# DLRM tower: clock warm-up matmuls on TensorE, a different spread of the gathered-pack transposes, and a reordered schedule for the MLP layers and the last two tiles

A Trainium2 kernel in raw Bass, reviewed for correctness before it was run.

## The reference

~~~python
import numpy as np
import jax
import jax.numpy as jnp
def _softmax(x, axis=-1):
    return jax.nn.softmax(x, axis=axis)
def _gelu(x):
    return jax.nn.gelu(x, approximate=True)
def _silu(x):
    return jax.nn.silu(x)
def _sigmoid(x):
    return jax.nn.sigmoid(x)
def _layernorm(x, axis=-1, eps=1e-05):
    m = jnp.mean(x, axis=axis, keepdims=True)
    v = jnp.var(x, axis=axis, keepdims=True)
    return (x - m) / jnp.sqrt(v + eps)
def _scatter_add(tgt, idx, src, axis=0):
    return tgt.at[idx].add(src)
def _segment_sum(src, seg, n):
    return jax.ops.segment_sum(src, seg, n)
kernel_name = 'mk_dlrm_tower_d1_rec_r8_acc687'
def setup_inputs(seed: int=0):
    np.random.seed(seed)
    _w = jnp.asarray
    def _rec_inputs():
        import jax
        import jax.numpy as jnp
        _tk = jax.random.key(seed)
        ids = jnp.stack([jax.random.randint(jax.random.fold_in(_tk, 200 + f), (512,), 0, v, jnp.int32) for f, v in enumerate([1000, 1250, 1000, 12500, 1000, 1250, 125000, 1250, 1250, 1000, 1250, 1250, 1250, 12500, 1000, 1000, 1000, 1250, 1000, 12500, 1250, 1250, 12500, 1250, 1250, 1000])], axis=1)
        tbl_0 = 0.05 * jax.random.normal(jax.random.fold_in(_tk, 500 + 0), (1000, 128), jnp.float32)
        tbl_1 = 0.05 * jax.random.normal(jax.random.fold_in(_tk, 500 + 1), (1250, 128), jnp.float32)
        tbl_2 = 0.05 * jax.random.normal(jax.random.fold_in(_tk, 500 + 2), (1000, 128), jnp.float32)
        tbl_3 = 0.05 * jax.random.normal(jax.random.fold_in(_tk, 500 + 3), (12500, 128), jnp.float32)
        tbl_4 = 0.05 * jax.random.normal(jax.random.fold_in(_tk, 500 + 4), (1000, 128), jnp.float32)
        tbl_5 = 0.05 * jax.random.normal(jax.random.fold_in(_tk, 500 + 5), (1250, 128), jnp.float32)
        tbl_6 = 0.05 * jax.random.normal(jax.random.fold_in(_tk, 500 + 6), (125000, 128), jnp.float32)
        tbl_7 = 0.05 * jax.random.normal(jax.random.fold_in(_tk, 500 + 7), (1250, 128), jnp.float32)
        tbl_8 = 0.05 * jax.random.normal(jax.random.fold_in(_tk, 500 + 8), (1250, 128), jnp.float32)
        tbl_9 = 0.05 * jax.random.normal(jax.random.fold_in(_tk, 500 + 9), (1000, 128), jnp.float32)
        tbl_10 = 0.05 * jax.random.normal(jax.random.fold_in(_tk, 500 + 10), (1250, 128), jnp.float32)
        tbl_11 = 0.05 * jax.random.normal(jax.random.fold_in(_tk, 500 + 11), (1250, 128), jnp.float32)
        tbl_12 = 0.05 * jax.random.normal(jax.random.fold_in(_tk, 500 + 12), (1250, 128), jnp.float32)
        tbl_13 = 0.05 * jax.random.normal(jax.random.fold_in(_tk, 500 + 13), (12500, 128), jnp.float32)
        tbl_14 = 0.05 * jax.random.normal(jax.random.fold_in(_tk, 500 + 14), (1000, 128), jnp.float32)
        tbl_15 = 0.05 * jax.random.normal(jax.random.fold_in(_tk, 500 + 15), (1000, 128), jnp.float32)
        tbl_16 = 0.05 * jax.random.normal(jax.random.fold_in(_tk, 500 + 16), (1000, 128), jnp.float32)
        tbl_17 = 0.05 * jax.random.normal(jax.random.fold_in(_tk, 500 + 17), (1250, 128), jnp.float32)
        tbl_18 = 0.05 * jax.random.normal(jax.random.fold_in(_tk, 500 + 18), (1000, 128), jnp.float32)
        tbl_19 = 0.05 * jax.random.normal(jax.random.fold_in(_tk, 500 + 19), (12500, 128), jnp.float32)
        tbl_20 = 0.05 * jax.random.normal(jax.random.fold_in(_tk, 500 + 20), (1250, 128), jnp.float32)
        tbl_21 = 0.05 * jax.random.normal(jax.random.fold_in(_tk, 500 + 21), (1250, 128), jnp.float32)
        tbl_22 = 0.05 * jax.random.normal(jax.random.fold_in(_tk, 500 + 22), (12500, 128), jnp.float32)
        tbl_23 = 0.05 * jax.random.normal(jax.random.fold_in(_tk, 500 + 23), (1250, 128), jnp.float32)
        tbl_24 = 0.05 * jax.random.normal(jax.random.fold_in(_tk, 500 + 24), (1250, 128), jnp.float32)
        tbl_25 = 0.05 * jax.random.normal(jax.random.fold_in(_tk, 500 + 25), (1000, 128), jnp.float32)
        _rk = jax.random.fold_in(_tk, 7)
        r_dense_x = -0.000514642 + 1.00011 * jax.random.normal(jax.random.fold_in(_rk, 101), (512, 128), jnp.float32)
        W_top1 = 0.0456912 * jax.random.normal(jax.random.fold_in(_tk, 801), (479, 512), jnp.float32)
        W_top2 = 0.0441942 * jax.random.normal(jax.random.fold_in(_tk, 802), (512, 256), jnp.float32)
        W_top3 = 0.0625 * jax.random.normal(jax.random.fold_in(_tk, 803), (256, 1), jnp.float32)
        b_top1 = jnp.zeros((512,), jnp.float32)
        b_top2 = jnp.zeros((256,), jnp.float32)
        return (r_dense_x, ids, tbl_0, tbl_1, tbl_2, tbl_3, tbl_4, tbl_5, tbl_6, tbl_7, tbl_8, tbl_9, tbl_10, tbl_11, tbl_12, tbl_13, tbl_14, tbl_15, tbl_16, tbl_17, tbl_18, tbl_19, tbl_20, tbl_21, tbl_22, tbl_23, tbl_24, tbl_25, W_top1, b_top1, W_top2, b_top2, W_top3)
    r_dense_x, ids, tbl_0, tbl_1, tbl_2, tbl_3, tbl_4, tbl_5, tbl_6, tbl_7, tbl_8, tbl_9, tbl_10, tbl_11, tbl_12, tbl_13, tbl_14, tbl_15, tbl_16, tbl_17, tbl_18, tbl_19, tbl_20, tbl_21, tbl_22, tbl_23, tbl_24, tbl_25, W_top1, b_top1, W_top2, b_top2, W_top3 = _rec_inputs()
    def _L0_rec_setup():
        import jax, jax.numpy as jnp
        import numpy as np
        F = 26
        D = 128
        B = 2048
        _TRIU_I, _TRIU_J = np.triu_indices(F + 1, k=1)
        _TRIU_I = jnp.asarray(_TRIU_I)
        _TRIU_J = jnp.asarray(_TRIU_J)
        key = jax.random.key(seed)
        k1, k2 = jax.random.split(key)
        sparse_x = jax.random.normal(k1, (B, F, D), dtype=jnp.float32)
        dense_x = jax.random.normal(k2, (B, D), dtype=jnp.float32)
        return {'sparse_x': sparse_x, 'dense_x': dense_x}
    _L0_rec_all = _L0_rec_setup()
    _L0_rec_in = {k: v for k, v in _L0_rec_all.items() if k in ()}
    del _L0_rec_all
    return {'r_dense_x': r_dense_x, 'ids': ids, 'tbl_0': tbl_0, 'tbl_1': tbl_1, 'tbl_2': tbl_2, 'tbl_3': tbl_3, 'tbl_4': tbl_4, 'tbl_5': tbl_5, 'tbl_6': tbl_6, 'tbl_7': tbl_7, 'tbl_8': tbl_8, 'tbl_9': tbl_9, 'tbl_10': tbl_10, 'tbl_11': tbl_11, 'tbl_12': tbl_12, 'tbl_13': tbl_13, 'tbl_14': tbl_14, 'tbl_15': tbl_15, 'tbl_16': tbl_16, 'tbl_17': tbl_17, 'tbl_18': tbl_18, 'tbl_19': tbl_19, 'tbl_20': tbl_20, 'tbl_21': tbl_21, 'tbl_22': tbl_22, 'tbl_23': tbl_23, 'tbl_24': tbl_24, 'tbl_25': tbl_25, 'W_top1': W_top1, 'b_top1': b_top1, 'W_top2': W_top2, 'b_top2': b_top2, 'W_top3': W_top3}
def reference(r_dense_x, ids, tbl_0, tbl_1, tbl_2, tbl_3, tbl_4, tbl_5, tbl_6, tbl_7, tbl_8, tbl_9, tbl_10, tbl_11, tbl_12, tbl_13, tbl_14, tbl_15, tbl_16, tbl_17, tbl_18, tbl_19, tbl_20, tbl_21, tbl_22, tbl_23, tbl_24, tbl_25, W_top1, b_top1, W_top2, b_top2, W_top3):
    import jax
    import jax.numpy as jnp
    def _L0_rec_ref(sparse_x, dense_x):
        import jax, jax.numpy as jnp
        import numpy as np
        F = 26
        D = 128
        B = 2048
        _TRIU_I, _TRIU_J = np.triu_indices(F + 1, k=1)
        _TRIU_I = jnp.asarray(_TRIU_I)
        _TRIU_J = jnp.asarray(_TRIU_J)
        combined = jnp.concatenate([sparse_x, dense_x[:, None, :]], axis=1)
        interact = jnp.einsum('bfd,bgd->bfg', combined, combined)
        return interact[:, _TRIU_I, _TRIU_J]
    e = jnp.stack([tbl_0[ids[:, 0]], tbl_1[ids[:, 1]], tbl_2[ids[:, 2]], tbl_3[ids[:, 3]], tbl_4[ids[:, 4]], tbl_5[ids[:, 5]], tbl_6[ids[:, 6]], tbl_7[ids[:, 7]], tbl_8[ids[:, 8]], tbl_9[ids[:, 9]], tbl_10[ids[:, 10]], tbl_11[ids[:, 11]], tbl_12[ids[:, 12]], tbl_13[ids[:, 13]], tbl_14[ids[:, 14]], tbl_15[ids[:, 15]], tbl_16[ids[:, 16]], tbl_17[ids[:, 17]], tbl_18[ids[:, 18]], tbl_19[ids[:, 19]], tbl_20[ids[:, 20]], tbl_21[ids[:, 21]], tbl_22[ids[:, 22]], tbl_23[ids[:, 23]], tbl_24[ids[:, 24]], tbl_25[ids[:, 25]]], axis=1)
    z = _L0_rec_ref(e, r_dense_x)
    z = z.reshape(z.shape[0], -1)
    h = jnp.concatenate([z, r_dense_x], axis=1)
    h = jnp.maximum(h @ W_top1 + b_top1, 0.0)
    h = jnp.maximum(h @ W_top2 + b_top2, 0.0)
    y = h @ W_top3
    return y
_drawn_inputs = setup_inputs
def setup_inputs(seed=0):
    import zlib
    import numpy as np
    out = dict(_drawn_inputs(seed))
    spreads = {'b_top1': (0.0, 0.1), 'b_top2': (0.0, 0.1)}
    factors = {}
    for name, (base, spread) in spreads.items():
        noise = np.random.default_rng([zlib.crc32(name.encode()), seed]).standard_normal(out[name].shape)
        drawn = base * np.exp(spread * noise) if base else spread * noise
        out[name] = jnp.asarray(drawn.astype(out[name].dtype))
    for name, factor in factors.items():
        out[name] = (out[name] * factor).astype(out[name].dtype)
    return out
~~~

## The kernel before

This version passed the check below.

~~~python
from contextlib import ExitStack
import concourse.bass as bass
from concourse import mybir
from concourse.alu_op_type import AluOpType as ALU
F32 = mybir.dt.float32
F32R = mybir.dt.float32r
I32 = mybir.dt.int32
ACT = mybir.ActivationFunctionType
P = 128
BATCH, DIM = 512, 128
FEATS = 26
SLOTS = FEATS + 1
HID1, HID2 = 512, 256
PAIRS = SLOTS * (SLOTS - 1) // 2
ROWS = [1000, 1250, 1000, 12500, 1000, 1250, 125000, 1250, 1250, 1000, 1250, 1250, 1250,
        12500, 1000, 1000, 1000, 1250, 1000, 12500, 1250, 1250, 12500, 1250, 1250, 1000]
NUM_SELECTED = 9
SELECTED = sorted(range(FEATS), key=lambda f: (ROWS[f], f))[:NUM_SELECTED]
GATHERED = [f for f in range(FEATS) if f not in SELECTED]
FEATURE_OF = SELECTED + GATHERED + [FEATS]
TABLE_PARTS = 125
SPRAY = 112
MAX_CHUNKS = max(ROWS[f] for f in SELECTED) // TABLE_PARTS
TILES = BATCH // P
QUAD = 32
PER_GROUP = P // QUAD
GROUPS = P // PER_GROUP
COLS = SLOTS - 1
BANK = 512
GROUPS_PER_BANK = 4
GROUPS_PER_SET = 8
SETS = GROUPS // GROUPS_PER_SET
PACK = 4
PACKS = -(-len(GATHERED) // PACK)
LOW = SLOTS // 2
RECT = LOW * (SLOTS - LOW)
PAIR_CHUNKS = [(k, min(P, PAIRS - k)) for k in range(0, PAIRS, P)]
K1 = len(PAIR_CHUNKS) + 1
M1, M2 = HID1 // P, HID2 // P
def pair_order():
    order = [(i, j) for j in range(LOW, SLOTS) for i in range(LOW)]
    for m in range(1, SLOTS - LOW):
        if m < LOW:
            order += [(i, m) for i in range(m)]
        order += [(LOW + i, LOW + m) for i in range(m)]
    return order
def first_layer_rows():
    rows = []
    for s, u in pair_order():
        i, j = sorted((FEATURE_OF[s], FEATURE_OF[u]))
        rows.append(i * SLOTS - i * (i + 1) // 2 + j - i - 1)
    return rows + list(range(PAIRS, PAIRS + DIM))
EARLY = [[], [], [0], [1], [2], [3], [4, 5], [6, 7], [8]]
NUM_EARLY = sum(map(len, EARLY))
def dlrm_kernel(nc, x_t, ids, ids_t, tables, w1, w2, small, y):
    chunks = [ROWS[f] // TABLE_PARTS for f in SELECTED]
    onehots_before = [sum(chunks[:k]) for k in range(NUM_SELECTED + 1)]
    RAW, SPLIT = 3, 2
    IDS = 3
    with ExitStack() as ctx:
        def sb(name, shape, dt=F32):
            return ctx.enter_context(nc.sbuf_tensor(name, shape, dt))
        def ps(name, shape):
            return ctx.enter_context(nc.psum_tensor(name, shape, F32))
        def sem(name):
            return ctx.enter_context(nc.semaphore(name))
        ident = sb("ident", [P, P])
        row_of = sb("row_of", [P, 2, MAX_CHUNKS])
        ids_sb = sb("ids_sb", [P, TILES, FEATS], I32)
        ids_row = sb("ids_row", [P, IDS, BATCH], I32)
        raw = sb("raw", [P, RAW, MAX_CHUNKS, DIM])
        high = sb("high", [P, SPLIT, MAX_CHUNKS, DIM], F32R)
        low = sb("low", [P, SPLIT, MAX_CHUNKS, DIM], F32R)
        hot = sb("hot", [P, SPLIT, MAX_CHUNKS, BATCH], F32R)
        gathered = sb("gathered", [P, TILES, len(GATHERED), DIM])
        vecs = sb("vecs", [DIM, TILES, GROUPS, PER_GROUP, QUAD])
        xt_sb = sb("xt_sb", [DIM, BATCH])
        inter = sb("inter", [P, 2, COLS, GROUPS])
        square_room = sb("square_room", [P, (COLS + LOW + 1) * QUAD])
        square = square_room[:, 0:COLS * QUAD].rearrange("p (j i) -> p j i", i=QUAD)
        packed = sb("packed", [P, 2, PAIRS])
        pairs_t = sb("pairs_t", [P, 2, len(PAIR_CHUNKS), P])
        h1 = sb("h1", [P, M1, P])
        h2 = sb("h2", [P, M2, P])
        w1_sb = sb("w1_sb", [P, K1, HID1])
        w2_sb = sb("w2_sb", [P, M1, HID2])
        small_sb = sb("small_sb", [P, M1 + 2 * M2])
        b1_sb, b2_sb, w3_sb = small_sb[:, 0:M1], small_sb[:, M1:M1 + M2], small_sb[:, M1 + M2:]
        y_sb = sb("y_sb", [1, BATCH])
        ps_embed = ps("ps_embed", [P, 2, BANK])
        ps_trans = ps("ps_trans", [P, 2, BANK])
        ps_inter = ps("ps_inter", [P, 2, 2, BANK])
        ps_h1 = [[ps_embed[:, 0, m * P:(m + 1) * P] for m in range(M1)]] * (TILES - 1) + [
            [ps_inter[:, m // 2, m % 2, 0:P] for m in range(M1)]]
        ps_h2 = ps_embed[:, 1, 0:M2 * P].rearrange("p (m b) -> p m b", m=M2)
        ps_y = ps_embed[0:1, 1, M2 * P:M2 * P + P]
        ids_loaded = sem("ids_loaded")
        x_loaded = sem("x_loaded")
        weights_loaded = sem("weights_loaded")
        table_loaded = [sem(f"table_loaded{i}") for i in range(RAW)]
        ids_row_loaded = [sem(f"ids_row_loaded{i}") for i in range(IDS)]
        pack_gathered = [sem(f"pack_gathered{i}") for i in range(TILES * PACKS)]
        consts_ready = sem("consts_ready")
        pads_zeroed = sem("pads_zeroed")
        high_ready = sem("high_ready")
        low_ready = sem("low_ready")
        hot_ready = sem("hot_ready")
        embed_ready = sem("embed_ready")
        embed_stored = sem("embed_stored")
        dense_stored = sem("dense_stored")
        trans_ready = sem("trans_ready")
        trans_stored = sem("trans_stored")
        inter_ready = sem("inter_ready")
        inter_stored_dve = sem("inter_stored_dve")
        inter_stored_act = sem("inter_stored_act")
        squared = sem("squared")
        pairs_packed = sem("pairs_packed")
        h1_ready = sem("h1_ready")
        h1_stored = sem("h1_stored")
        h2_ready = sem("h2_ready")
        h2_stored = sem("h2_stored")
        y_ready = sem("y_ready")
        y_copied = sem("y_copied")
        y_written = sem("y_written")
        block = ctx.enter_context(nc.Block())
        def pack_features(n):
            t, g = divmod(n, PACKS)
            return t, g * PACK, min((g + 1) * PACK, len(GATHERED))
        def late_packs(t):
            if t + 1 >= TILES:
                return []
            return [n for n in range((t + 1) * PACKS, (t + 2) * PACKS) if n >= NUM_EARLY]
        def first_packs():
            return [n for n in range(PACKS) if n >= NUM_EARLY]
        def slot_of_all(s):
            return vecs[:, :, :, :, s].rearrange("d t g r -> d t r g")
        def by_group(columns):
            return columns.rearrange("p (t r g) -> p t r g", t=TILES, g=GROUPS)
        def inter_block(t, s, r):
            n = t * SETS + s
            q = slice(r * QUAD, (r + 1) * QUAD)
            out = inter[q, t % 2, :, s * GROUPS_PER_SET:(s + 1) * GROUPS_PER_SET].rearrange(
                "p j (a g) -> p a g j", a=2)
            src = ps_inter[q, n % 2, :, 0:GROUPS_PER_BANK * PER_GROUP * COLS].rearrange(
                "p a (g r j) -> p a g r j", g=GROUPS_PER_BANK, r=PER_GROUP)[:, :, :, r]
            return out, src
        @block.sync
        def _(sp):
            def load_table(k):
                f, c = SELECTED[k], chunks[k]
                if k >= RAW:
                    sp.wait_ge(low_ready, k - RAW + 1)
                src = tables[f].rearrange("(p c) d -> p c d", c=c)
                sp.dma_start(raw[0:SPRAY, k % RAW, 0:c], src[0:SPRAY]).then_inc(table_loaded[k % RAW], 16)
                sp.dma_start(raw[SPRAY:TABLE_PARTS, k % RAW, 0:c],
                             src[SPRAY:TABLE_PARTS]).then_inc(table_loaded[k % RAW], 16)
            def load_ids_row(k):
                if k >= IDS:
                    sp.wait_ge(hot_ready, onehots_before[k - IDS + 1])
                f = SELECTED[k]
                sp.dma_start(ids_row[:, k % IDS], ids_t[f:f + 1, :].broadcast_to([P, BATCH])
                             ).then_inc(ids_row_loaded[k % IDS], 16)
            sp.dma_start(ids_sb[:], ids.rearrange("(t p) f -> p t f", p=P)).then_inc(ids_loaded, 16)
            for k in range(2):
                load_ids_row(k)
                load_table(k)
            sp.dma_start(xt_sb[:], x_t).then_inc(x_loaded, 16)
            for k in range(2, 4):
                load_ids_row(k)
                load_table(k)
            for c, (k0, n) in enumerate(PAIR_CHUNKS):
                sp.dma_start(w1_sb[0:n, c], w1[k0:k0 + n]).then_inc(weights_loaded, 16)
            sp.dma_start(w1_sb[:, K1 - 1], w1[PAIRS:PAIRS + DIM]).then_inc(weights_loaded, 16)
            sp.dma_start(w2_sb[:], w2.rearrange("(c p) n -> p c n", p=P)).then_inc(weights_loaded, 16)
            sp.dma_start(small_sb[:], small).then_inc(weights_loaded, 16)
            for k in range(4, NUM_SELECTED):
                load_ids_row(k)
                load_table(k)
            sp.wait_ge(y_copied, TILES)
            sp.dma_start(y, y_sb[:]).then_inc(y_written, 16)
            sp.wait_ge(y_written, 16)
        WEIGHT_DMAS = len(PAIR_CHUNKS) + 3
        @block.gpsimd
        def _(pool):
            def gather(n):
                t, f0, f1 = pack_features(n)
                for f in range(f0, f1):
                    table = tables[GATHERED[f]]
                    nc.gpsimd.indirect_dma_start(
                        gathered[:, t, f], None, table,
                        bass.IndirectOffsetOnAxis(ids_sb[:, t, GATHERED[f]:GATHERED[f] + 1], 0),
                    ).then_inc(pack_gathered[n], 16)
            for kind, c in enumerate(sorted(set(chunks))):
                nc.gpsimd.iota(row_of[:, kind, 0:c], [[1, c]], base=0, channel_multiplier=c,
                               allow_small_or_imprecise_dtypes=True).then_inc(consts_ready, 1)
            nc.gpsimd.memset(ident[:], 1.0).then_inc(consts_ready, 1)
            pool.wait_ge(consts_ready, len(set(chunks)) + 1)
            nc.gpsimd.affine_select(ident[:], ident[:], pattern=[[-1, P]], compare_op=ALU.is_equal,
                                    fill=0.0, base=0, channel_multiplier=1).then_inc(consts_ready, 1)
            pool.wait_ge(ids_loaded, 16)
            for n in range(TILES * PACKS):
                gather(n)
        NUM_CONSTS = len(set(chunks)) + 2
        @block.tensor
        def _(pe):
            trans_uses = [0]
            def trans_bank():
                n = trans_uses[0]
                trans_uses[0] += 1
                if n >= 2:
                    pe.wait_ge(trans_stored, n - 1)
                return ps_trans[:, n % 2, :].rearrange("p (f b) -> p f b", b=P)
            def transpose_pack(n):
                t, f0, f1 = pack_features(n)
                pe.wait_ge(pack_gathered[n], 16 * (f1 - f0))
                bank = trans_bank()
                for f in range(f0, f1):
                    last = nc.tensor.transpose(bank[:, f - f0], gathered[:, t, f], ident[:])
                last.then_inc(trans_ready, 1)
            def select(k):
                if k >= 2:
                    pe.wait_ge(embed_stored, k - 1)
                pe.wait_ge(high_ready, k + 1)
                for c in range(chunks[k]):
                    pe.wait_ge(hot_ready, onehots_before[k] + c + 1)
                    nc.tensor.matmul(ps_embed[:, k % 2], high[0:TABLE_PARTS, k % SPLIT, c],
                                     hot[0:TABLE_PARTS, k % SPLIT, c], start=(c == 0), stop=False)
                pe.wait_ge(low_ready, k + 1)
                for c in range(chunks[k]):
                    last = nc.tensor.matmul(ps_embed[:, k % 2], low[0:TABLE_PARTS, k % SPLIT, c],
                                            hot[0:TABLE_PARTS, k % SPLIT, c],
                                            start=False, stop=(c == chunks[k] - 1))
                last.then_inc(embed_ready, 1)
            def interact(t, s):
                n = t * SETS + s
                if n >= 2:
                    pe.wait_ge(inter_stored_dve, n - 1)
                    pe.wait_ge(inter_stored_act, n - 1)
                for g in range(GROUPS_PER_SET):
                    group = vecs[:, t, s * GROUPS_PER_SET + g]
                    bank, at = divmod(g, GROUPS_PER_BANK)
                    width = PER_GROUP * COLS
                    last = nc.tensor.matmul(
                        ps_inter[:, n % 2, bank, at * width:(at + 1) * width],
                        group, group[:, :, 1:SLOTS],
                        start=True, stop=True)
                last.then_inc(inter_ready, 1)
            def transpose_pairs(t):
                pe.wait_ge(pairs_packed, t + 1)
                bank = trans_bank()
                for c, (k0, n) in enumerate(PAIR_CHUNKS):
                    last = nc.tensor.transpose(bank[0:n, c], packed[:, t % 2, k0:k0 + n], ident[:])
                last.then_inc(trans_ready, 1)
                return trans_uses[0]
            def layer1(t, pairs_use):
                if t == 0:
                    pe.wait_ge(weights_loaded, 16 * WEIGHT_DMAS)
                    pe.wait_ge(embed_stored, NUM_SELECTED)
                else:
                    pe.wait_ge(h1_stored, M1 * t)
                if t == TILES - 1:
                    pe.wait_ge(inter_stored_dve, SETS * TILES)
                    pe.wait_ge(inter_stored_act, SETS * TILES)
                pe.wait_ge(trans_stored, pairs_use)
                for m in range(M1):
                    cols = slice(m * P, (m + 1) * P)
                    for c, (k0, n) in enumerate(PAIR_CHUNKS):
                        nc.tensor.matmul(ps_h1[t][m], w1_sb[0:n, c, cols], pairs_t[0:n, t % 2, c],
                                         start=(c == 0), stop=False)
                    nc.tensor.matmul(ps_h1[t][m], w1_sb[:, K1 - 1, cols], xt_sb[:, t * P:(t + 1) * P],
                                     start=False, stop=True).then_inc(h1_ready, 1)
            def layer2(t):
                if t >= 1:
                    pe.wait_ge(h2_stored, t)
                    pe.wait_ge(y_copied, t)
                for m in range(M2):
                    for c in range(M1):
                        if m == 0:
                            pe.wait_ge(h1_stored, M1 * t + c + 1)
                        last = nc.tensor.matmul(ps_h2[:, m], w2_sb[:, c, m * P:(m + 1) * P], h1[:, c],
                                                start=(c == 0), stop=(c == M1 - 1))
                last.then_inc(h2_ready, 1)
            def layer3(t):
                pe.wait_ge(h2_stored, t + 1)
                for c in range(M2):
                    last = nc.tensor.matmul(ps_y, w3_sb[:, c:c + 1], h2[:, c],
                                            start=(c == 0), stop=(c == M2 - 1))
                last.then_inc(y_ready, 1)
            pe.wait_ge(consts_ready, NUM_CONSTS)
            for k in range(NUM_SELECTED):
                select(k)
                for n in EARLY[k]:
                    transpose_pack(n)
            for n in first_packs():
                transpose_pack(n)
            pe.wait_ge(pads_zeroed, 1)
            pe.wait_ge(dense_stored, 1)
            pe.wait_ge(embed_stored, NUM_SELECTED)
            pairs_use = {}
            uses_before_tile = {0: trans_uses[0]}
            for t in range(TILES):
                pe.wait_ge(trans_stored, uses_before_tile[t])
                late = late_packs(t)
                for s in range(SETS):
                    interact(t, s)
                    if s == 0 and t >= 2:
                        layer3(t - 2)
                    if s == 1 and t >= 1:
                        pairs_use[t - 1] = transpose_pairs(t - 1)
                    if s == 2 and 1 <= t < TILES - 1:
                        layer1(t - 1, pairs_use[t - 1])
                    if s == 3 and 1 <= t < TILES - 1:
                        layer2(t - 1)
                    for n in late[s::SETS]:
                        transpose_pack(n)
                uses_before_tile[t + 1] = trans_uses[0]
            for t in (TILES - 2, TILES - 1):
                if t == TILES - 1:
                    pairs_use[t] = transpose_pairs(t)
                layer1(t, pairs_use[t])
                layer2(t)
                layer3(t)
        @block.scalar
        def _(act):
            trans_uses = [0]
            def split_high(k):
                act.wait_ge(table_loaded[k % RAW], 32 * (k // RAW + 1))
                if k >= SPLIT:
                    act.wait_ge(embed_ready, k - SPLIT + 1)
                nc.scalar.activation(high[0:TABLE_PARTS, k % SPLIT, 0:chunks[k]],
                                     raw[0:TABLE_PARTS, k % RAW, 0:chunks[k]],
                                     ACT.Copy).then_inc(high_ready, 1)
            def store_embed(k):
                act.wait_ge(embed_ready, k + 1)
                nc.scalar.activation(slot_of_all(k), by_group(ps_embed[:, k % 2]), ACT.Copy).then_inc(embed_stored, 1)
            def store_pack(n):
                t, f0, f1 = pack_features(n)
                u = trans_uses[0]
                trans_uses[0] += 1
                act.wait_ge(trans_ready, u + 1)
                slot = NUM_SELECTED + f0
                out = vecs[:, t, :, :, slot:slot + f1 - f0].rearrange("d g r f -> d f r g")
                bank = ps_trans[:, u % 2, 0:(f1 - f0) * P].rearrange("p (f r g) -> p f r g", f=f1 - f0, g=GROUPS)
                nc.scalar.activation(out, bank, ACT.Copy).then_inc(trans_stored, 1)
            def store_pairs(t):
                u = trans_uses[0]
                trans_uses[0] += 1
                act.wait_ge(trans_ready, u + 1)
                if t >= 2:
                    act.wait_ge(h1_ready, M1 * (t - 1))
                bank = ps_trans[:, u % 2, :].rearrange("p (f b) -> p f b", b=P)
                full = len(PAIR_CHUNKS) - 1
                rest = PAIR_CHUNKS[-1][1]
                nc.scalar.activation(pairs_t[:, t % 2, 0:full], bank[:, 0:full], ACT.Copy)
                nc.scalar.activation(pairs_t[0:rest, t % 2, full], bank[0:rest, full],
                                     ACT.Copy).then_inc(trans_stored, 1)
            def store_inter(t, s):
                n = t * SETS + s
                act.wait_ge(inter_ready, n + 1)
                if s == 0 and t >= 2:
                    act.wait_ge(squared, t - 1)
                for r in (2, 3):
                    last = nc.scalar.activation(*inter_block(t, s, r), ACT.Copy)
                last.then_inc(inter_stored_act, 1)
            def store_y(t):
                act.wait_ge(y_ready, t + 1)
                nc.scalar.activation(y_sb[:, t * P:(t + 1) * P], ps_y, ACT.Copy).then_inc(y_copied, 1)
            def relu1(t):
                if t >= 1:
                    act.wait_ge(h2_ready, t)
                for m in range(M1):
                    act.wait_ge(h1_ready, M1 * t + (m + 1 if t == TILES - 1 else M1))
                    nc.scalar.activation(h1[:, m], ps_h1[t][m], ACT.Relu, bias=b1_sb[:, m:m + 1]
                                         ).then_inc(h1_stored, 1)
            def relu2(t):
                act.wait_ge(h2_ready, t + 1)
                if t >= 1:
                    act.wait_ge(y_ready, t)
                for m in range(M2):
                    last = nc.scalar.activation(h2[:, m], ps_h2[:, m], ACT.Relu, bias=b2_sb[:, m:m + 1])
                last.then_inc(h2_stored, 1)
            split_high(0)
            for k in range(NUM_SELECTED):
                if k + 1 < NUM_SELECTED:
                    split_high(k + 1)
                if k == 0:
                    act.wait_ge(x_loaded, 16)
                    nc.scalar.activation(slot_of_all(SLOTS - 1), by_group(xt_sb[:]), ACT.Copy).then_inc(dense_stored, 1)
                store_embed(k)
                for n in EARLY[k]:
                    store_pack(n)
            for n in first_packs():
                store_pack(n)
            act.wait_ge(weights_loaded, 16 * WEIGHT_DMAS)
            for t in range(TILES):
                late = late_packs(t)
                for s in range(SETS):
                    if s == 3 and 1 <= t < TILES - 1:
                        relu1(t - 1)
                    store_inter(t, s)
                    if s == 0 and t >= 2:
                        relu2(t - 2)
                        store_y(t - 2)
                    if s == 1 and t >= 1:
                        store_pairs(t - 1)
                    for n in late[s::SETS]:
                        store_pack(n)
            for t in (TILES - 2, TILES - 1):
                if t == TILES - 1:
                    store_pairs(t)
                relu1(t)
                relu2(t)
                store_y(t)
        @block.vector
        def _(dve):
            def split_low(k):
                dve.wait_ge(high_ready, k + 1)
                nc.vector.tensor_sub(low[0:TABLE_PARTS, k % SPLIT, 0:chunks[k]],
                                     raw[0:TABLE_PARTS, k % RAW, 0:chunks[k]],
                                     high[0:TABLE_PARTS, k % SPLIT, 0:chunks[k]].bitcast(F32)
                                     ).then_inc(low_ready, 1)
            def make_hot(k):
                kind = sorted(set(chunks)).index(chunks[k])
                dve.wait_ge(ids_row_loaded[k % IDS], 16 * (k // IDS + 1))
                if k >= SPLIT:
                    dve.wait_ge(embed_ready, k - SPLIT + 1)
                for c in range(chunks[k]):
                    nc.vector.tensor_scalar(hot[0:TABLE_PARTS, k % SPLIT, c], ids_row[0:TABLE_PARTS, k % IDS],
                                            row_of[0:TABLE_PARTS, kind, c:c + 1], None,
                                            ALU.is_equal).then_inc(hot_ready, 1)
            def store_inter(t, s):
                n = t * SETS + s
                dve.wait_ge(inter_ready, n + 1)
                for r in (0, 1):
                    last = nc.vector.tensor_copy(*inter_block(t, s, r))
                last.then_inc(inter_stored_dve, 1)
            def pack_pairs(t):
                dve.wait_ge(inter_stored_dve, SETS * (t + 1))
                dve.wait_ge(inter_stored_act, SETS * (t + 1))
                nc.vector.transpose(square, inter[:, t % 2]).then_inc(squared, 1)
                dve.wait_ge(squared, t + 1)
                out = packed[:, t % 2]
                last = nc.vector.tensor_copy(out[:, 0:RECT].rearrange("p (j i) -> p j i", i=LOW),
                                             square[:, LOW - 1:COLS, 0:LOW])
                at = RECT
                flat = square_room[:, :]
                step = LOW * QUAD + LOW
                for m in range(1, SLOTS - LOW):
                    first = (m - 1) * QUAD
                    if m < LOW:
                        out2 = out[:, at:at + 2 * m].rearrange("p (two i) -> p two i", two=2)
                        src2 = flat[:, first:first + 2 * step].rearrange("p (two x) -> p two x", two=2)
                        last = nc.vector.tensor_copy(out2, src2[:, :, 0:m])
                        at += 2 * m
                    else:
                        last = nc.vector.tensor_copy(out[:, at:at + m], flat[:, first + step:first + step + m])
                        at += m
                last.then_inc(pairs_packed, 1)
            dve.wait_ge(consts_ready, NUM_CONSTS)
            nc.vector.memset(vecs[:].rearrange("d t g r s -> d (t g r) s")[:, :, SLOTS:QUAD], 0.0).then_inc(pads_zeroed, 1)
            for k in range(NUM_SELECTED):
                make_hot(k)
                split_low(k)
            for t in range(TILES):
                for s in range(SETS):
                    store_inter(t, s)
                pack_pairs(t)
def kernel(**inputs):
    import numpy as np
    import concourse.bacc as bacc
    from concourse.bass_utils import run_bass_kernel_spmd as run
    a = {k: np.asarray(v) for k, v in inputs.items()}
    arrays = {
        "x_t": np.ascontiguousarray(a["r_dense_x"].T),
        "ids": np.ascontiguousarray(a["ids"]),
        "ids_t": np.ascontiguousarray(a["ids"].T),
        "w1": np.ascontiguousarray(a["W_top1"][first_layer_rows()]),
        "w2": np.ascontiguousarray(a["W_top2"]),
        "small": np.ascontiguousarray(np.concatenate(
            [a["b_top1"].reshape(M1, P).T, a["b_top2"].reshape(M2, P).T, a["W_top3"].reshape(M2, P).T], axis=1)),
    }
    for f in range(FEATS):
        arrays[f"table{f}"] = np.ascontiguousarray(a[f"tbl_{f}"])
    nc = bacc.Bacc("TRN2", target_bir_lowering=False, num_devices=1)
    dram = {name: nc.dram_tensor(name, v.shape, mybir.dt.from_np(v.dtype), kind="ExternalInput").ap()
            for name, v in arrays.items()}
    y = nc.dram_tensor("y", (1, BATCH), F32, kind="ExternalOutput").ap()
    dlrm_kernel(nc, dram["x_t"], dram["ids"], dram["ids_t"], [dram[f"table{f}"] for f in range(FEATS)],
                dram["w1"], dram["w2"], dram["small"], y)
    return run(nc, [arrays], core_ids=[0]).results[0]["y"].reshape(BATCH, 1)
~~~

## The change

The change aims to keep TensorE busy and warm without altering any arithmetic. Ten identity matmuls into an idle `ps_inter` bank lift the clock gate while the first tables load. The transposes of gathered packs are spread differently: one moves later in the select phase, and the last set of a tile takes the surplus pack, ahead of `layer2`. In the tail, the layers of tiles 2 and 3 are interleaved on TensorE and ScalarE, so that one engine works while the other evacuates PSUM.

~~~diff
--- before.py
+++ after.py
@@ -49,10 +49,11 @@
     for s, u in pair_order():
         i, j = sorted((FEATURE_OF[s], FEATURE_OF[u]))
         rows.append(i * SLOTS - i * (i + 1) // 2 + j - i - 1)
     return rows + list(range(PAIRS, PAIRS + DIM))
-EARLY = [[], [], [0], [1], [2], [3], [4, 5], [6, 7], [8]]
+EARLY = [[], [], [0], [1], [2], [3], [4, 5], [6], [7, 8]]
 NUM_EARLY = sum(map(len, EARLY))
+WARM_UP = 10
 def dlrm_kernel(nc, x_t, ids, ids_t, tables, w1, w2, small, y):
     chunks = [ROWS[f] // TABLE_PARTS for f in SELECTED]
     onehots_before = [sum(chunks[:k]) for k in range(NUM_SELECTED + 1)]
     RAW, SPLIT = 3, 2
@@ -127,10 +128,11 @@
             t, g = divmod(n, PACKS)
             return t, g * PACK, min((g + 1) * PACK, len(GATHERED))
         def late_packs(t):
             if t + 1 >= TILES:
-                return []
-            return [n for n in range((t + 1) * PACKS, (t + 2) * PACKS) if n >= NUM_EARLY]
+                return [[]] * SETS
+            packs = [n for n in range((t + 1) * PACKS, (t + 2) * PACKS) if n >= NUM_EARLY]
+            return [packs[s:s + 1] for s in range(SETS - 1)] + [packs[SETS - 1:]]
         def first_packs():
             return [n for n in range(PACKS) if n >= NUM_EARLY]
         def slot_of_all(s):
             return vecs[:, :, :, :, s].rearrange("d t g r -> d t r g")
@@ -286,8 +288,10 @@
                     last = nc.tensor.matmul(ps_y, w3_sb[:, c:c + 1], h2[:, c],
                                             start=(c == 0), stop=(c == M2 - 1))
                 last.then_inc(y_ready, 1)
             pe.wait_ge(consts_ready, NUM_CONSTS)
+            for _ in range(WARM_UP):
+                nc.tensor.matmul(ps_inter[:, 0, 0, 0:P], ident[:], ident[:], start=True, stop=True)
             for k in range(NUM_SELECTED):
                 select(k)
                 for n in EARLY[k]:
                     transpose_pack(n)
@@ -308,19 +312,21 @@
                     if s == 1 and t >= 1:
                         pairs_use[t - 1] = transpose_pairs(t - 1)
                     if s == 2 and 1 <= t < TILES - 1:
                         layer1(t - 1, pairs_use[t - 1])
+                    for n in late[s]:
+                        transpose_pack(n)
                     if s == 3 and 1 <= t < TILES - 1:
                         layer2(t - 1)
-                    for n in late[s::SETS]:
-                        transpose_pack(n)
                 uses_before_tile[t + 1] = trans_uses[0]
-            for t in (TILES - 2, TILES - 1):
-                if t == TILES - 1:
-                    pairs_use[t] = transpose_pairs(t)
-                layer1(t, pairs_use[t])
-                layer2(t)
-                layer3(t)
+            t = TILES - 1
+            layer1(t - 1, pairs_use[t - 1])
+            pairs_use[t] = transpose_pairs(t)
+            layer2(t - 1)
+            layer1(t, pairs_use[t])
+            layer3(t - 1)
+            layer2(t)
+            layer3(t)
         @block.scalar
         def _(act):
             trans_uses = [0]
             def split_high(k):
@@ -396,22 +402,25 @@
                 late = late_packs(t)
                 for s in range(SETS):
                     if s == 3 and 1 <= t < TILES - 1:
                         relu1(t - 1)
+                    if s == 0 and t >= 2:
+                        relu2(t - 2)
                     store_inter(t, s)
                     if s == 0 and t >= 2:
-                        relu2(t - 2)
                         store_y(t - 2)
                     if s == 1 and t >= 1:
                         store_pairs(t - 1)
-                    for n in late[s::SETS]:
+                    for n in late[s]:
                         store_pack(n)
-            for t in (TILES - 2, TILES - 1):
-                if t == TILES - 1:
-                    store_pairs(t)
-                relu1(t)
-                relu2(t)
-                store_y(t)
+            t = TILES - 1
+            relu1(t - 1)
+            store_pairs(t)
+            relu2(t - 1)
+            relu1(t)
+            store_y(t - 1)
+            relu2(t)
+            store_y(t)
         @block.vector
         def _(dve):
             def split_low(k):
                 dve.wait_ge(high_ready, k + 1)
~~~

## The check

The check is the build for the chip, then a run in the instruction-level simulator with its race detector on. The run must end, and the outputs must be finite and agree with the reference within bounds. The ways it can end:

A. it passes
B. a data race: two accesses to the same memory (SBUF, PSUM or DRAM) that nothing orders, a PSUM bank conflict among them
C. a semaphore race: a wait that different increments can meet, or an increment or clear that is not ordered with a wait and can change what the wait sees
D. deadlock or hang: instructions wait on each other for ever, whether the build finds the cycle, the simulator stops, or the run times out
E. NaN or inf turns up in an output or on the way
F. wrong values: finite, but they differ from the reference by more than the check allows
G. a read of memory that was never written or still holds another tile's data, or an access out of bounds
H. the build refuses the kernel: no space, an operand or instruction that the hardware rules do not allow, or a check of the builder such as low-precision accumulation
I. the chip stops the program with an error

## The review, before the run

Constants: SETS = 4, TILES = 4, 17 gathered features, PACKS = 5, M1 = 4. All nine selected tables have 8 chunks, so `NUM_CONSTS` is 3.

**Order of `ps_trans` uses (highest risk).** PE and ACT each count `trans_uses`, so both must visit packs and pairs in one order.
- `EARLY` still holds 9 packs and both engines read it: uses 0–8. `first_packs()` is empty.
- `late_packs` gives `[[9],[],[],[]]`, `[[10],[11],[12],[13,14]]`, `[[15],[16],[17],[18,19]]`, then four empty lists. No pack is lost or repeated.
- Tile 0, both engines: pack 9 is use 9.
- Tile 1: pack 10, pairs(0), packs 11, 12, 13, 14 are uses 10–15.
- Tile 2: pack 15, pairs(1), packs 16–19 are uses 16–21.
- Tile 3: pairs(2) is use 22. Tail: pairs(3) is use 23.

ACT gives the same list. `uses_before_tile` is 9, 10, 16, 22, so every pack of a tile is in `vecs` before that tile's `interact`.

**Two packs in set 3, before `layer2`.** In tile 1, packs 13 and 14 wait for `trans_stored` 13 and 14. Those are met by pack 11 (ACT set 1) and pack 12 (ACT set 2), both ahead of `relu1(0)`. `layer2(0)` then needs `h1_stored`, and `relu1(0)` needs only `layer1(0)` from set 2. There is no cycle. Tile 2 repeats this with 19 and 20.

**`relu2(t - 2)` ahead of `store_inter(t, 0)`.** It needs `h2_ready` t−1, from the `layer2` that ends the previous PE tile. That `layer2` depends only on earlier ACT work. The later `layer3(t - 2)` waits for `h2_stored`, so it cannot stall on this move.

**Tail.** PE runs layer1(2), pairs(3), layer2(2), layer1(3), layer3(2), layer2(3), layer3(3). ACT runs relu1(2), pairs(3), relu2(2), relu1(3), y(2), relu2(3), y(3).
- `layer1(2)` waits for `trans_stored` 23 and `h1_stored` 8, both met by ACT before its tail.
- pairs(3) needs `pairs_packed` 4, hence `store_inter(3,3)`, which precedes the ACT tail.
- `layer2(2)` waits for `y_copied` 2 (`store_y(1)`, tile 3 set 0) and `h1_stored` 9–12.
- `layer1(3)` waits for `h1_stored` 12, `trans_stored` 24 and both inter counts at 16.
- `layer3(2)` waits for `h2_stored` 3, and `layer2(3)` for `y_copied` 3. ACT reaches `store_y(2)` after `relu1(3)`, which needs only `layer1(3)`.

All of these can be met in order.

**Buffers used again.**
- `h1`: `relu1(3)` waits for `h2_ready` 3, so `layer2(2)` has finished reading.
- `h2`: `relu2(3)` waits for `y_ready` 3.
- `pairs_t[:, 1]`: `store_pairs(3)` waits for `h1_ready` 8, so `layer1(1)` is done.
- `packed[:, 1]`: DVE reaches it after `inter_ready` values that PE raises later than `transpose_pairs(1)`.
- `ps_embed` bank 1 holds both `ps_h2` and `ps_y`. In the tail, each PE write waits for the last ACT read, through `h2_stored` or `y_copied`; moving `layer3(2)` behind `layer1(3)` puts no other write to that bank between.
- `ps_embed` bank 0: `relu1(2)` still waits for all four groups, `h1_ready` 12.
- `ps_inter`: `layer1(3)` writes only after all 16 evacuations by both readers.

**Warm-up.** `ident` is complete when PE passes `wait_ge(consts_ready, NUM_CONSTS)`. The target `ps_inter[:, 0, 0, 0:P]` is 128 fp32 columns in one bank, and no other engine touches it before `inter_ready`. `interact(0, 0)` later writes the bank with `start=True`, so no warm-up value or written bit survives. The ten matmuls overwrite one another with no wait; the Trainium skill's PSUM page says matmuls complete in program order. The existing `select` chain already writes one address repeatedly without waits.

**Numerics and semaphores.** Operands, accumulation order and evacuation arithmetic are unchanged. Each semaphore touched by the reordering has one incrementing engine, apart from the DMA semaphores, whose counts do not change.

The place deserving least trust is the unsynchronised repeated write of the warm-up loop under the race detector, followed by the hand-interleaved tail.

Chances: A 93%, B 2.5%, C 0.5%, D 2%, E 0.3%, F 0.7%, G 0.3%, H 0.5%, I 0.2%.

Forecast: A

## The result

The version passed the check.

## Which parts matter

Each of these was run through the same check:

- the change without its part at lines 290 to 290 (from `for k in range(NUM_SELECTED):`) of the kernel before: passed the check

## Why

The result is case A. The code accounts for it as follows. Only the warm-up was removed on its own.

**One order for `ps_trans` on two engines.** PE and ACT each count `trans_uses`. ACT identifies a use only by `act.wait_ge(trans_ready, u + 1)`, so the two program orders must agree.
- `EARLY` and `late_packs(t)` are shared. With 4 sets and 5 packs per tile, the late lists are `[[9],[],[],[]]`, `[[10],[11],[12],[13,14]]`, `[[15],[16],[17],[18,19]]`, then empty lists.
- With pairs(0) to pairs(3), both engines count uses 0 to 23 in the same order.
- A slip: had ACT kept the old round-robin spread, its tile 1 would have begun with packs 10 and 14. PE puts pairs(0) second. The count would still be met, and ACT would copy pair data into `vecs`. The `vecs` slots of pack 14 would then hold wrong data, and `layer1(0)`, which waits for `trans_stored` 12, would no longer be ordered after `store_pairs(0)` (not run).

**Transposes moved ahead of `layer2`.** In tile 1, packs 13 and 14 are uses 14 and 15. `pe.wait_ge(trans_stored, n - 1)` asks for 13 and 14, which ACT supplies with packs 11 and 12 in sets 1 and 2. Neither store sits behind `layer2(0)`.

**`relu2(t - 2)` ahead of `store_inter(t, 0)`.** Its `h2_ready` comes from `layer2(t - 2)`, the last call of PE's previous tile. That call needs only ACT work already placed earlier, so ACT does not wait on something PE holds behind `store_inter(t, 0)`.

**The tail.** PE runs `layer2(t - 1)`, `layer1(t, pairs_use[t])`, `layer3(t - 1)`, `layer2(t)`.
- `ps_h2` and `ps_y` share bank 1 of `ps_embed`. `layer2(3)` waits for `h2_stored` 3 and for `y_copied` 3 through `pe.wait_ge(y_copied, t)`, so both ACT reads have finished.
- `layer3(2)` waits for `h2_stored` 3 before its `start` touches that bank.
- `relu1(3)` overwrites `h1` only after `act.wait_ge(h2_ready, t)` reaches 3.
- `layer1(3)` writes `ps_inter` only after both evacuation counts reach 16.
- A slip: place `layer2(3)` ahead of `layer3(2)` on PE. `layer2(3)` would wait for `y_copied` 3, which `store_y(2)` raises only after the later `layer3(2)`. That would be a deadlock (not run).

**Warm-up.** The loop follows `pe.wait_ge(consts_ready, NUM_CONSTS)`, so `ident` is complete; ahead of that wait it would race with Pool (not run). Its target is columns 0 to 127 of one `ps_inter` bank, which has no reader yet. `interact(0, 0)` writes columns 0 to 415 of that bank with `start=True`, covering all of them.

The version without the inserted loop also passed, so passing this check does not depend on it. The full version passed too, so ten unsynchronised writes by one engine to one address did not trip the race detector.

**Not settled.** No run isolates the pack spread, the `relu2` move or the tail; their safety rests on the counts and on the pass of the whole. No timing is shown, so the evidence does not say whether the change saves time.

## On a chip

The pass says nothing about whether the ten matmuls lift the clock: the Trainium skill's TensorE page describes a free-running activity window of about 3.4 µs, and no chip timing is shown. The orderings rest on semaphores attached to the producing instructions and on program order within each engine, both visible in the code; no chip run is shown.

## The review in hindsight

The forecast was right. The deciding step was to number every `ps_trans` use, 0 to 23, and to find that PE and ACT give the same list. It then walked the hand-written tail with actual `h1_stored`, `h2_stored` and `y_copied` values. That covers the two ways in which this reordering could most easily fail: a mismatched copy and a cycle of waits.

The place it trusted least, the repeated write of the warm-up loop, did no harm in this check. The run without the loop passes, and so does the run with it. The review's own comparison with the `select` chain, which already writes one address repeatedly, pointed that way.

One small imprecision: the tail paragraph says `relu1(3)` "needs only `layer1(3)`". It also waits for `h2_ready` 3. This does no harm, because `layer2(2)` precedes `layer1(3)` on PE, and the review lists that wait a few lines later under buffers.

## What to carry to other kernels

When a change reorders work on two engines that match by a running count, write out the numbered sequence on each engine and compare them; the semaphore cannot tell one use from another. In a hand-interleaved tail, check each wait against the call that raises it, follow that call's own waits back across the engines, and confirm that none of them depends on a call that stands behind the waiter on its engine. For throwaway matmuls, check that their operand is ready, that no other engine reads or writes their bank meanwhile, that no accumulation group is open in it, and that the next real write starts a new accumulation group over the same columns.
